# A change to a kernel

A Trainium2 kernel in raw Bass. Each change is traced through the code before it is run; then its result is given, and at the end why.

## The inputs

The reference program's inputs, by name, type and shape:

~~~text
x: float32 [32, 32, 512]
ctx_1024: float32 [32, 257, 512]
mask_Bx1xS2_if1: int32 [32, 1, 257]
L0_xattn_Wq: float32 [512, 512]
L0_xattn_bq: float32 [512]
L0_xattn_Wk: float32 [512, 512]
L0_xattn_bk: float32 [512]
L0_xattn_Wv: float32 [512, 512]
L0_xattn_bv: float32 [512]
L0_xattn_Wo: float32 [512, 512]
L0_xattn_bo: float32 [512]
L0_attn_qkv_weights: float32 [512, 1536]
L0_ffn_q_w: float32 [512, 512]
L0_ffn_q_b: float32 [512]
L0_ffn_k_w: float32 [512, 256]
L0_ffn_k_b: float32 [256]
L0_ffn_v_w: float32 [512, 256]
L0_ffn_v_b: float32 [256]
L0_ffn_o_w: float32 [512, 512]
L0_ffn_o_b: float32 [512]
L0_ffn_router_w: float32 [512, 8]
L0_ffn_router_b: float32 [8]
L0_ffn_w1: float32 [8, 512, 1024]
L0_ffn_b1: float32 [8, 1024]
L0_ffn_w2: float32 [8, 1024, 512]
L0_ffn_b2: float32 [8, 512]
L1_attn_Wq: float32 [2, 128, 512]
L1_attn_Wk: float32 [128, 512]
L1_attn_Wv: float32 [128, 512]
L1_attn_Wo: float32 [512, 256]
L1_ffn_router_w: float32 [8, 512]
L1_ffn_w1: float32 [8, 512, 2048]
L1_ffn_w2: float32 [8, 2048, 512]
~~~

## The kernel

This version passes the check below. Parts that the changes do not touch are left out, as marked.

~~~python
from contextlib import ExitStack
import numpy as np
import concourse.bass as bass
from concourse import mybir
F32 = mybir.dt.float32
F32R = mybir.dt.float32r
I32 = mybir.dt.int32
U32 = mybir.dt.uint32
ALU = mybir.AluOpType
ACT = mybir.ActivationFunctionType
X = mybir.AxisListType.X
ds = bass.ds
P = 128
B, S, D = 32, 32, 512
# ... lines 15 to 18 left out
NB = P // S
SL = 4
H, DH = 16, 32
G = 4
LAT, KPH = 256, 16
E = 8
ST = 2 * B * S // P + E - 1
F0, F1 = 1024, 2048
HS = 128
# ... lines 28 to 39 left out
def tables():
# ... lines 41 to 47 left out
    theta = np.float32(10000.0) ** (np.float32(-2.0) * np.arange(0, HS, 2, dtype=np.float32) / np.float32(HS))
# ... lines 49 to 75 left out
class Core:
    def __init__(self, nc, ctx, A):
        self.nc, self.A = nc, A
        self.sb = lambda name, shape, dt=F32: ctx.enter_context(nc.sbuf_tensor(name, shape, dt))
        self.x = self.sb("x", [P, T, D])
        self.rows = self.sb("rows", [P, T, D])
# ... lines 82 to 88 left out
        dram = lambda name, rows: nc.dram_tensor(name, [rows, D], F32, kind="Internal").ap()
        self.rows_out = dram("rows_out", (T + 1) * P)
        self.sums = [dram(f"sums{n}", (T + 1) * P) for n in range(2)]
        self.v_last = nc.dram_tensor("v_last", [B, D], F32, kind="Internal").ap()
# ... lines 93 to 95 left out
def phase_cross0(nc, core):
# ... lines 97 to 100 left out
    with ExitStack() as ctx:
        sb = lambda name, shape, dt=F32: ctx.enter_context(nc.sbuf_tensor("c0_" + name, shape, dt))
        sem = semaphores(nc, ctx, "c0_")
        pb = lambda name, banks: ctx.enter_context(nc.psum_tensor("c0_" + name, [P, banks, 512], F32))
        wq, wo = sb("wq", [P, K, D]), sb("wo", [P, K, D])
        wk, wv = core.rows[:, 0:K, :], core.rows[:, K:2 * K, :]
        wkh, wkl, wvh, wvl = (sb(n, [P, K, D], F32R) for n in ("wkh", "wkl", "wvh", "wvl"))
        zero = sb("zero", [P, D])
        bq, bk = sb("bq", [P, G]), sb("bk", [P, G])
        bv, bo = sb("bv", [P, D]), sb("bo", [P, D])
# ... lines 111 to 118 left out
        xn = sb("xn", [P, D])
# ... lines 120 to 122 left out
        v = sb("v", [P, 2, 2, D])
        vlast = sb("vlast", [B, D])
# ... lines 125 to 129 left out
        o = sb("o", [P, D])
        oT = sb("oT", [P, K, P])
        KV = pb("KV", 3)
        SC = pb("SC", 2)
# ... lines 134 to 170 left out
        def _(sp):
# ... lines 172 to 204 left out
            for spare in (core.rows_out, *core.sums):
# ... lines 206 to 256 left out
        def _(dve):
# ... lines 258 to 296 left out
            dve.tensor_tensor(klast[:].rearrange("p b g -> p g b"), SC[:, 0, 0:G * B].rearrange("p (g b) -> p g b", g=G),
# ... lines 298 to 307 left out
            def tile(j, first=False, last=False):
# ... lines 309 to 313 left out
                for b in range(NB):
                    i, s = NB * j + b, b % 2
                    more = not (last and b == NB - 1)
                    for hf in range(2):
                        heads = slice(2 * hf, 2 * hf + 2)
                        dve.drain()
                        dve.wait_ge(scores_ready, 2 * i + hf + 1)
                        dve.scalar_tensor_tensor(sm[:, s, heads, :], SC[:, :, 0:SK], float(DH) ** -0.5,
# ... lines 322 to 324 left out
                        dve.tensor_reduce(nmax[:, s, heads], sm[:, s, heads, :], X, ALU.max, negate=True)\
# ... lines 326 to 360 left out
        def _(act):
# ... lines 362 to 365 left out
            def copy_t(out, u, bank):
                act.wait_ge(t_ready, u)
                act.activation(out, TB[:, bank, 0:out.free_size()], ACT.Copy).then_inc(t_free[bank], 1)
            def high_ctx(r, loads, slot, e):
                act.wait_ge(ctx_in[r], 16 * loads)
                act.activation(ctxh[:, slot, :, e, :], raw[:, r], ACT.Copy).then_inc(ctx_high, 1)
            act.wait_ge(wk_in, 16)
            act.activation(wkh[:], wk, ACT.Copy).then_inc(w_high, 1)
# ... lines 374 to 376 left out
            act.activation(wvh[:], wv, ACT.Copy).then_inc(w_high, 1)
# ... lines 378 to 410 left out
        def _(pe):
            def free(bank, v):
# ... lines 413 to 418 left out
            def make_q(v):
                free(0, v)
# ... lines 421 to 435 left out
            def scores(i, b, hf):
                pe.wait_ge(masked, 2 * i + hf + 1)
                pe.sem_inc(scores_begun, 1)
                for g in range(G):
                    for r in range(2 * hf, 2 * hf + 2):
                        rows = slice(S * r, S * r + S)
                        op = pe.matmul(SC[S * g:S * g + S, r % 2, 0:SK], qT[rows, g, b, :], kT[rows, b // 2, b % 2, g, :],
# ... lines 443 to 458 left out
            for g in range(G):
                for k in range(K):
                    op = pe.matmul(SC[:, 0, B * g:B * g + B], wk[:, k, P * g:P * g + P], lastT[:, k, :],
# ... lines 462 to 467 left out
            def turn(j, n):
                free(n % 2, USES // 2 * j + n // 2)
# ... lines 470 to 475 left out
            def output(j, n):
                turn(j, n)
                free(0, USES // 2 * j + (n - 1) // 2 + 1)
# ... lines 479 to 486 left out
            def tile(j, first=False, last=False):
                for b in range(NB):
                    i, s = NB * j + b, b % 2
                    slot = (b // 2 + 1) % 2
                    keys, values = not (last and b >= 2), not (last and b == NB - 1)
# ... lines 492 to 516 left out
                    if values:
# ... lines 518 to 526 left out
                    if values:
# ... lines 528 to 547 left out
def phase_self0(nc, core):
    A, x, tab = core.A, core.x, core.tab
    with ExitStack() as ctx:
# ... lines 551 to 554 left out
        CHUNKS = ("Q", "K", "V", "LQK", "LV", "OUT")
        DEEP = {c: K for c in CHUNKS} | {"OUT": 2}
        WIDE = {c: D for c in CHUNKS} | {"LV": LAT}
        raw = {c: sb("raw" + c, [P, DEEP[c], WIDE[c]]) for c in CHUNKS}
        high = {c: sb("high" + c, [P, DEEP[c], WIDE[c]], F32R) for c in CHUNKS}
        low = {c: sb("low" + c, [P, DEEP[c], WIDE[c]], F32R) for c in CHUNKS}
        latb, latob = sb("latb", [P, LC]), sb("latob", [P, D])
# ... lines 562 to 564 left out
        xn = [sb(f"xn{n}", [P, D]) for n in range(2)]
        xh, xl = ([sb(f"{a}{n}", [P, K, P], F32R) for n in range(2)] for a in ("xh", "xl"))
        qT, kn, vn = sb("qT", [P, H, 32]), sb("kn", [P, D]), sb("vn", [P, D])
# ... lines 568 to 575 left out
        SC = [ctx.enter_context(nc.psum_tensor(f"s0_SC{n}", [P, 512], F32)) for n in range(2)]
        PV = ctx.enter_context(nc.psum_tensor("s0_PV", [P, 512], F32))
        PIECES = {c: K if c in "QKV" else 1 for c in CHUNKS}
        chunk_in = {c: [sem(f"in{c}{i}") for i in range(PIECES[c])] for c in CHUNKS}
        chunk_high, chunk_low = {c: sem("high" + c) for c in CHUNKS}, {c: sem("low" + c) for c in CHUNKS}
        biases_in, mhalf_set, rows_stored = sem("biases_in"), sem("mhalf_set"), sem("rows_stored")
        var_ready, rstd_ready, xn_ready, xh_ready = ([sem(f"{a}{n}") for n in range(2)] for a in ("var_ready", "rstd_ready", "xn_ready", "xh_ready"))
        made, free = ([sem(f"{a}{n}") for n in range(5)] for a in ("made", "free"))
# ... lines 584 to 590 left out
        BANK = {"Q": 0, "K": 1, "V": 2, "XT1": 3, "LQK": 4, "LV": 0, "AOT": 1, "XT0": 2, "OUT": 3, "LG": 1, "ROWST": 4}
        ORDER = (("Q", 0), ("K", 0), ("V", 0), ("XT1", 1), ("LQK", 1), ("AOT", 2), ("XT0", -1), ("LV", 1), ("OUT", 2), ("LG", 4), ("ROWST", 3))
        LAST_ORDERS = {T + 1: (("LG", 4), ("ROWST", 3), ("AOT", 2), ("LG", 3), ("OUT", 2)), T + 2: (("ROWST", 3), ("LG", 3))}
        PERIODS = range(-1, T + 1)
        place, counts = {}, [0] * 5
        for j in range(-1, T + 3):
            for name, lag in LAST_ORDERS.get(j, ORDER):
                if 0 <= j - lag < T:
                    counts[BANK[name]] += 1
                    place[name, j - lag] = (BANK[name], counts[BANK[name]])
        def bank(name, t):
            return R[:, place[name, t][0], :]
        def wait_made(eng, name, t):
            eng.wait_ge(made[place[name, t][0]], place[name, t][1])
        def wait_read(eng, name, t):
            eng.wait_ge(free[place[name, t][0]], place[name, t][1])
        def piece(a, c, i):
            return a[c][:, i:i + 1, :] if PIECES[c] > 1 else a[c][:]
        def is_tile(t):
            return 0 <= t < T
        block = ctx.enter_context(nc.Block())
        @block.sync
        def _(sp):
            for c in ("Q", "K", "V"):
                n = "QKV".index(c)
                for k in range(K):
                    sp.dma_start(raw[c][:, k, :], A["wqkv"][P * k:P * k + P, D * n:D * n + D]).then_inc(chunk_in[c][k], 16)
# ... lines 618 to 629 left out
        def _(pool):
# ... lines 631 to 636 left out
            def low_chunk(c):
                pool.wait_ge(chunk_high[c], 1)
                pool.tensor_tensor(piece(low, c, 0), piece(raw, c, 0), piece(high, c, 0).bitcast(F32), ALU.subtract).then_inc(chunk_low[c], 1)
# ... lines 640 to 650 left out
        def _(dve):
            by_head = lambda a: a.rearrange("p (h k) -> p h k", h=H)
            flat = lambda a: a.rearrange("p h k -> p (h k)")
# ... lines 654 to 667 left out
            def low_x(n, t):
                dve.wait_ge(xh_ready[n], t + 1)
                dve.tensor_tensor(xl[n][:].rearrange("p k n -> p (k n)"), bank(f"XT{n}", t),
                                  xh[n][:].rearrange("p k n -> p (k n)").bitcast(F32), ALU.subtract)\
                   .then_inc(free[place[f"XT{n}", t][0]], 1)
            def low_chunk(c, first=0, last=K):
                for i in range(first, last):
                    dve.wait_ge(chunk_high[c], i + 1)
                    dve.tensor_tensor(piece(low, c, i), piece(raw, c, i), piece(high, c, i).bitcast(F32), ALU.subtract)\
                       .then_inc(chunk_low[c], 1)
            def add_heads(t):
                dve.wait_ge(pv_made[0], t + 1)
                dve.drain()
                dve.tensor_tensor(hm[:], by_head(PV[:]), ri[0][:].unsqueeze(2).to_broadcast([P, H, DH]), ALU.mult).then_inc(heads_read, 1)
                dve.drain()
                dve.tensor_tensor(x[:, t, :], x[:, t, :], flat(hm[:]), ALU.add)
                variance(1, t)
            def query_T(t):
                wait_made(dve, "Q", t)
                dve.transpose(flat(qT[:]), bank("Q", t)).then_inc(free[place["Q", t][0]], 1)
            def latent_heads(t):
                dve.wait_ge(pv_made[1], t + 1)
                dve.drain()
                dve.tensor_tensor(ao[:].rearrange("p (h k) -> p h k", h=H), PV[:, 0:LAT].rearrange("p (h k) -> p h k", h=H),
                                  ri[1][:].unsqueeze(2).to_broadcast([P, H, KPH]), ALU.mult).then_inc(ao_ready, 1)
            def latent_query_key(t):
# ... lines 694 to 699 left out
                dve.tensor_tensor(lkn[:], bank("LQK", t)[:, LAT:2 * LAT], latb[:, LAT:2 * LAT], ALU.add)\
                   .then_inc(free[place["LQK", t][0]], 1)
                dve.drain()
                dve.transpose(flat(lqT[:]), flat(qpad[:]))
                dve.transpose(lkT[:], lkn[:]).then_inc(lqT_ready, 1)
            def latent_value(t):
                wait_made(dve, "LV", t)
                dve.tensor_tensor(lvn[:], bank("LV", t)[:, 0:LAT], latb[:, 2 * LAT:LC], ALU.add).then_inc(free[place["LV", t][0]], 1)
            def shift0(t):
                dve.wait_ge(sc_made[0], t + 1)
                dve.scalar_tensor_tensor(sm[0][:], by_head(SC[0][:]), float(DH) ** -0.5,
# ... lines 711 to 715 left out
            def shift1(t):
                dve.wait_ge(sc_made[1], t + 1)
                dve.tensor_reduce(nm[1][:], by_head(SC[1][:]), X, ALU.max, negate=True)
                dve.drain()
                dve.tensor_tensor(sm[1][:], by_head(SC[1][:]), nm[1][:].unsqueeze(2).to_broadcast([P, H, S]), ALU.add)\
                   .then_inc(shifted[1], 1)
            def exps(n, t):
                dve.wait_ge(exp_done[n], t + 1)
                dve.transpose(flat(pT[n][:]), flat(sm[n][:])).then_inc(pT_ready[n], 1)
# ... lines 725 to 727 left out
            def low_ao(t):
                dve.wait_ge(aoh_ready, t + 1)
                dve.tensor_tensor(aol[:].rearrange("p k n -> p (k n)"), bank("AOT", t)[:, 0:LAT],
                                  aoh[:].rearrange("p k n -> p (k n)").bitcast(F32), ALU.subtract).then_inc(free[place["AOT", t][0]], 1)
            def output(t):
                wait_made(dve, "OUT", t)
                dve.tensor_tensor(core.rows[:, t, :], bank("OUT", t), latob[:], ALU.add).then_inc(free[place["OUT", t][0]], 1)
            def logits(t):
                wait_made(dve, "LG", t)
                dve.tensor_tensor(lg[:, t, :], bank("LG", t)[:, 0:E], rb[:], ALU.add).then_inc(free[place["LG", t][0]], 1)
            for j in PERIODS:
# ... lines 739 to 777 left out
                if is_tile(j - 4):
                    logits(j - 4)
                if is_tile(j - 1):
                    exps(1, j - 1)
            logits(T - 3)
            latent_heads(T - 1)
            low_ao(T - 1)
            logits(T - 2)
            output(T - 1)
            logits(T - 1)
# ... lines 788 to 799 left out
        def _(act):
            def high_chunk(c, first=0, last=None):
                for i in range(first, last or PIECES[c]):
                    act.wait_ge(chunk_in[c][i], 16)
                    act.activation(piece(high, c, i), piece(raw, c, i), ACT.Copy).then_inc(chunk_high[c], 1)
            def copy(name, t, out):
                wait_made(act, name, t)
                act.activation(out, bank(name, t), ACT.Copy).then_inc(free[place[name, t][0]], 1)
            def high_x(n, t):
                wait_made(act, f"XT{n}", t)
                act.activation(xh[n][:].rearrange("p k n -> p (k n)"), bank(f"XT{n}", t), ACT.Copy).then_inc(xh_ready[n], 1)
            def high_ao(t):
                wait_made(act, "AOT", t)
                act.activation(aoh[:].rearrange("p k n -> p (k n)"), bank("AOT", t)[:, 0:LAT], ACT.Copy).then_inc(aoh_ready, 1)
# ... lines 814 to 816 left out
            def rows_T(t):
                wait_made(act, "ROWST", t)
                act.activation(rowsT[:].rearrange("p k n -> p (k n)"), bank("ROWST", t), ACT.Copy).then_inc(free[place["ROWST", t][0]], 1)
            for j in PERIODS:
                if is_tile(j):
                    if j == 0:
                        high_chunk("V")
                    copy("K", j, kn[:])
                    copy("V", j, vn[:])
# ... lines 826 to 843 left out
                if is_tile(j - 3):
                    rows_T(j - 3)
            rows_T(T - 2)
            high_ao(T - 1)
            rows_T(T - 1)
# ... lines 849 to 851 left out
        def _(pe):
            def open_bank(name, t):
                b, n = place[name, t]
                if n > 1:
                    pe.wait_ge(free[b], n - 1)
            def transposes(name, t, src, count):
# ... lines 858 to 860 left out
                op.then_inc(made[place[name, t][0]], 1)
            def project(name, t, i, x_high, x_low, low_ready):
# ... lines 863 to 869 left out
                if i < 2 * deep:
                    op = pe.matmul(out, x_high[:, i // 2, :], (low, high)[i % 2][name][:, i // 2, :], start=(i == 0), stop=False)
                else:
                    op = pe.matmul(out, x_low[:, i - 2 * deep, :], high[name][:, i - 2 * deep, :], start=False, stop=(i == 3 * deep - 1))
                if i == 3 * deep - 1:
                    op.then_inc(made[place[name, t][0]], 1)
            def self_project(name, t, i):
                if name == "Q" and i == 0:
                    pe.wait_ge(xh_ready[0], t + 1)
                project(name, t, i, xh[0], xl[0], lambda: wait_read(pe, "XT0", t))
            def latent_project(name, t, i):
                if name == "LQK" and i == 0:
                    pe.wait_ge(xh_ready[1], t + 1)
                project(name, t, i, xh[1], xl[1], lambda: wait_read(pe, "XT1", t))
# ... lines 884 to 887 left out
            def heads(out, w, h, lhs, rhs, done):
                for b in range(NB):
                    rows = slice(S * b, S * b + S)
                    op = pe.matmul(out[rows, w * h:w * h + w], lhs[rows, h, :], rhs(rows), start=(h == 0), stop=(h == H - 1),
                                   skip_group_check=True)
                if h == H - 1:
                    op.then_inc(done, 1)
            def scores(t, h):
# ... lines 896 to 900 left out
                heads(SC[0], 32, h, qT, lambda rows: kn[rows, 32 * h:32 * h + 32], sc_made[0])
            def sums(t, h):
                if h == 0:
                    wait_read(pe, "V", t)
                    pe.wait_ge(pT_ready[0], t + 1)
                    if t > 1:
                        pe.wait_ge(ao_ready, t - 1)
                heads(PV, 32, h, pT[0], lambda rows: vn[rows, 32 * h:32 * h + 32], pv_made[0])
            def latent_scores(t, h):
# ... lines 910 to 913 left out
                heads(SC[1], 32, h, lqT, lambda rows: lkT[rows, 32 * (h // 2):32 * (h // 2) + 32], sc_made[1])
            def latent_sums(t, h):
# ... lines 916 to 919 left out
                heads(PV, KPH, h, pT[1], lambda rows: lvn[rows, KPH * h:KPH * h + KPH], pv_made[1])
            def logits(t):
                open_bank("LG", t)
                wait_read(pe, "ROWST", t)
                for k in range(K):
                    op = pe.matmul(bank("LG", t)[:, 0:E], rowsT[:, k, :], rw[:, k, :], start=(k == 0), stop=(k == K - 1))
                op.then_inc(made[place["LG", t][0]], 1)
            def rows_T(t):
                wait_read(pe, "OUT", t)
                transposes("ROWST", t, core.rows[:, t, :], K)
# ... lines 930 to 932 left out
            def x_T(n, t):
                pe.wait_ge(xn_ready[n], t + 1)
                transposes(f"XT{n}", t, xn[n], K)
            for j in PERIODS:
# ... lines 937 to 939 left out
                if is_tile(j - 1):
                    for h in range(H):
                        sums(j - 1, h)
# ... lines 943 to 951 left out
                if is_tile(j - 1):
                    x_T(1, j - 1)
# ... lines 954 to 961 left out
                if is_tile(j + 1):
                    x_T(0, j + 1)
# ... lines 964 to 972 left out
                if is_tile(j - 4):
                    if j == 4:
                        pe.wait_ge(biases_in, BIASES)
                    logits(j - 4)
                if is_tile(j - 3):
                    rows_T(j - 3)
            logits(T - 3)
            rows_T(T - 2)
# ... lines 981 to 983 left out
            logits(T - 2)
            for i in range(6):
                out_project(T - 1, i)
            rows_T(T - 1)
            logits(T - 1)
def phase_mixture(nc, core, n, F, biased, eps, scale, prefetch=None, out=None):
# ... lines 990 to 997 left out
    with ExitStack() as ctx:
# ... lines 999 to 1014 left out
        if biased:
            b1 = sb("b1", [P, E, NF])
            b2, b2r = sb("b2", [3 * 32, D]), sb("b2r", [3 * 32, D], F32R)
# ... lines 1018 to 1020 left out
        w2h, w2l = sb("w2h", [P, NF, D], F32R), sb("w2l", [P, NF, D], F32R)
# ... lines 1022 to 1027 left out
        values = hl if n else sb("values", [P, 2 * T, 3 * ST + 1], F32R)
        lane_hot = (hh[:, 0:T, :], hh[:, T:2 * T, :]) if n else (hh[:, 0:T, :], hl[:, 0:T, :])
        tile_hot = core.rows[:, 7, 0:2 * T * ST].rearrange("p (i m) -> p i m", m=ST)
        row_told, gate_told = values[:, 0:2 * T, 0:ST + 1], values[:, 0:2 * T, ST + 1:3 * ST + 1]
        token_hot = w1l[:, 0, 0:T * P].rearrange("p (t n) -> p t n", n=P)
        yh, yl = w1h[:, 0, 0:D], w1h[:, 1, 0:D]
# ... lines 1034 to 1087 left out
        def _(sp):
# ... lines 1089 to 1093 left out
            def loads(e, first):
                for q in range(PIECES):
# ... lines 1096 to 1103 left out
                    if first and q == RING - 1:
                        sp.dma_start(core.sums[n][0:T * P, :].rearrange("(t p) d -> p t d", p=P), x[:]).then_inc(sums_set, 16)
# ... lines 1106 to 1111 left out
            for t in range(T):
                sp.dma_start(x[:, t, :], core.sums[n][P * t:P * t + P, :]).then_inc(x_in[t], 16)
# ... lines 1114 to 1119 left out
        def _(dve):
# ... lines 1121 to 1215 left out
            def splits(e, first):
                if not first:
                    before = dve.value_load(core.tiles_before[0:1, ds(e, 1)], min_val=0, max_val=ST)
                for q in range(PIECES):
                    is_w1, c, k = piece(q)
                    if is_w1:
                        high, low = (w[:, k:k + 2, 512 * c:512 * c + 512] for w in (w1h, w1l))
                    else:
                        high, low = (w[:, 4 * c + k:4 * c + k + 2, :] for w in (w2h, w2l))
# ... lines 1225 to 1229 left out
                    else:
                        dve.tensor_copy(high, stage[:, q % RING])
                        dve.drain()
                    dve.tensor_tensor(low, stage[:, q % RING], high.bitcast(F32), ALU.subtract).then_inc(split, 1)
# ... lines 1234 to 1259 left out
        def _(pool):
# ... lines 1261 to 1270 left out
            def scatter(m):
# ... lines 1272 to 1276 left out
                pool.indirect_dma_start(core.sums[n], bass.IndirectOffsetOnAxis(ap=core.row_of[:, m:m + 1], axis=0),
# ... lines 1278 to 1305 left out
        def _(act):
            def high_x(m):
                act.wait_ge(xT_made, m + 1)
                act.activation(xh[:].rearrange("p k n -> p (k n)"), XP[:, 0, :], ACT.Copy).then_inc(xh_made, 1)
            def copy_x(m):
                act.wait_ge(xT_made, m + 1)
                act.activation(xf, XP[:, 0, :], ACT.Copy).then_inc(xf_made, 1)
            def ahead(m, c, e):
# ... lines 1314 to 1316 left out
                act.activation(h[c % 2], HP[:, c % 2, :], ACT.Copy).then_inc(h_copied, 1)
                if opens_next(m, c):
                    high_x(m + 1)
            def middle(m, c, e):
# ... lines 1321 to 1330 left out
                act.activation(hh[:, 4 * c:4 * c + 4, :].rearrange("p k n -> p (k n)"), g[c % 2], ACT.Copy).then_inc(hh_made, 1)
            def end(m, c, e):
                if c == NC - 1 and isinstance(m, int) and m == ST - 1:
                    act.wait_ge(token_hot_made, 1)
                    act.wait_ge(y_part, NC * m + 2 * NC)
                    act.activation(yh, YP[:, 0, :], ACT.Copy, scale=core.gate_of[:, m:m + 1]).then_inc(yh_made, 1)
                elif c == NC - 1:
# ... lines 1338 to 1341 left out
                    act.activation(y, YP[:, 0, :], ACT.Copy, scale=core.gate_of[:, ds(m, 1)]).then_inc(y_copied, 1)
            act.sem_inc(y_copied, 1)
            for q in range(RING):
                is_w1, c, k = piece(q)
                act.wait_ge(piece_in[q], 16)
                act.activation(w1h[:, k:k + 2, 512 * c:512 * c + 512], stage[:, q], ACT.Copy).then_inc(first_high, 1)
            if biased:
                for c in range(2):
                    act.wait_ge(mixT_made, c + 1)
                    act.activation(mixT[:, 4 * c:4 * c + 4, :].rearrange("p t n -> p (t n)"), TP[0:96, c, :], ACT.Copy)\
# ... lines 1352 to 1358 left out
        def _(pe):
            flat = lambda a: a.rearrange("p t e -> p (t e)")
            pe.wait_ge(picked, 1)
            pe.matmul(RP[:, 0, 0:TE + E], tab("before"), flat(scan[0][:, 4:4 + T + 1, :]), start=True, stop=False)
            pe.wait_ge(scanned, 1)
            pe.matmul(RP[:, 0, 0:TE + E], tab("ones"), flat(scan[3][:, 3:3 + T + 1, :]), start=False, stop=True).then_inc(counted, 1)
# ... lines 1365 to 1378 left out
            def rows_T(m):
                pe.wait_ge(rows_in, 16 * m + 16)
                for k in range(K):
                    op = pe.transpose(XP[:, 0, P * k:P * k + P], xg[:, P * k:P * k + P], tab("ident"))
                op.then_inc(xT_made, 1)
            def ahead(m, c, e):
                if opens_next(m, c):
                    rows_T(m + 1)
# ... lines 1387 to 1424 left out
            rows_T(0)
# ... lines 1426 to 1439 left out
class ContextInputs:
    def __init__(self, nc, ctx, A):
# ... lines 1442 to 1444 left out
        self.wqkv, self.wo, self.rw = sb("wqkv", [P, K, 4 * HS]), sb("wo", [P, 2, D]), sb("rw", [P, K, E])
        self.ctxl = sb("ctxl", [3 * B, D])
# ... lines 1447 to 1452 left out
    def load(self, sp):
        for t, a in ((self.wqkv, "wqkv1"), (self.wo, "wo1"), (self.rw, "rw1")):
            sp.dma_start(t[:], self.A[a].rearrange("(k p) n -> p k n", p=P)).then_inc(self.weights_in, 16)
        for i in range(3):
            sp.dma_start(self.ctxl[B * i:B * i + B, :], self.A["ctx"].rearrange("b k d -> b (k d)")[:, (SK - 1) * D:SK * D])\
# ... lines 1458 to 1461 left out
def phase_layer1(nc, core, inputs):
    A, x, tab = core.A, core.x, core.tab
    with ExitStack() as ctx:
        sb = lambda name, shape, dt=F32: ctx.enter_context(nc.sbuf_tensor("l1_" + name, shape, dt))
        sem = semaphores(nc, ctx, "l1_")
        W3 = 3 * HS
        FAR_T, FAR_N = 3, 3
        flat = lambda a: a.rearrange("p k n -> p (k n)")
# ... lines 1470 to 1472 left out
        ctxn = [sb(f"ctxn{n}", [P, NB, 2, D]) for n in range(FAR_N)]
        mhalf = sb("mhalf", [P, 1])
        stats, mv, veps, rstd = ([sb(f"{a}{n}", [P, w]) for n in range(3)] for a, w in (("stats", 6), ("mv", 2), ("veps", 1), ("rstd", 1)))
        wqkvh, wqkvl, woh, wol = (sb(n, shape, F32R) for n, shape in (("wqkvh", [P, K, 4 * HS]), ("wqkvl", [P, K, 4 * HS]),
                                                                     ("woh", [P, 2, D]), ("wol", [P, 2, D])))
        xn, xT0 = [sb(f"xn{n}", [P, D]) for n in range(2)], sb("xT0", [P, K, P])
# ... lines 1479 to 1481 left out
        lastT, ctxl3 = sb("lastT", [3 * B, P], F32R), sb("ctxl3", [3 * B, D], F32R)
        fm, fs, fi, ex = sb("fm", [P, 1]), sb("fs", [P, 1]), sb("fi", [P, 1]), sb("ex", [P, D])
        t1, t2, r = sb("t1", [P, W3]), sb("t2", [P, W3]), sb("r", [P, W3])
        v = [sb(f"v{n}", [P, HS]) for n in range(2)]
        rT, sm, pT = sb("rT", [P, 3, P]), sb("sm", [P, 2, P]), sb("pT", [P, 2, P])
        nm, rs, ri = sb("nm", [P, 2]), sb("rs", [P, 2]), sb("ri", [P, 2])
        o, rowsT = sb("o", [P, 2, HS]), sb("rowsT", [P, K, P])
        oh, ol = sb("oh", [P, 2, P], F32R), sb("ol", [P, 2, P], F32R)
        lg, lmax, lsum, linv = sb("lg", [P, T, E]), sb("lmax", [P, T]), sb("lsum", [P, T]), sb("linv", [P, T])
        R = ctx.enter_context(nc.psum_tensor("l1_R", [P, 8, 512], F32))
        weights_in = inputs.weights_in
        WEIGHTS = 16 * 6
        ctxT_in, ctxn_in = [sem(f"ctxT_in{t}") for t in range(T)], [sem(f"ctxn_in{t}") for t in range(T)]
        mhalf_set, rows_stored = sem("mhalf_set"), sem("rows_stored")
        var_ready, rstd_ready, xn_ready = ([sem(f"{a}{n}") for n in range(3)] for a in ("var_ready", "rstd_ready", "xn_ready"))
        made, free = ([sem(f"{a}{n}") for n in range(8)] for a in ("made", "free"))
        lsl_ready, fmax, fexp, r_made, shifted, exp_done = (
# ... lines 1499 to 1512 stand in the diff
                if 0 <= j - lag < (EARLY if name in ("ROWST", "LG") else T)]
        for name, t in uses + list(TAIL):
            b = (0 if t > EARLY and t % 2 == 0 else 5) if name in ("ROWST", "LG") else BANK[name]
            counts[b] += 1
            place[name, t] = (b, counts[b])
        def bank(name, t):
            return R[:, place[name, t][0], :]
        def wait_made(eng, name, t):
            eng.wait_ge(made[place[name, t][0]], place[name, t][1])
        def wait_read(eng, name, t):
            eng.wait_ge(free[place[name, t][0]], place[name, t][1])
        def is_tile(t):
            return 0 <= t < T
        block = ctx.enter_context(nc.Block())
        @block.sync
        def _(sp):
# ... lines 1529 to 1540 left out
            for t in range(T - FAR_T):
                wait_made(sp, "LS", t)
                load_ctxT(t + FAR_T)
                wait_made(sp, "LO", t)
# ... lines 1545 to 1550 left out
        def _(pool):
# ... lines 1552 to 1557 left out
            for j in PERIODS:
                if j == 0:
# ... lines 1560 to 1563 left out
                    for i, (low, raw, high) in enumerate(((wqkvl, wqkv, wqkvh), (wol, wo, woh))):
                        pool.wait_ge(w_high, i + 2)
                        pool.tensor_tensor(low[:], raw[:], high[:].bitcast(F32), ALU.subtract).then_inc(w_low, 1)
# ... lines 1567 to 1575 left out
        def _(dve):
# ... lines 1577 to 1586 left out
            def norm0(t):
                variance(0, t)
                if t > 0:
                    wait_made(dve, "XT0", t - 1)
                normed(0, t, xn[0][:])
            def low_x(t):
                dve.wait_ge(xh_ready, t + 1)
                dve.tensor_tensor(flat(xl[:]), bank("XT1", t), flat(xh[:]).bitcast(F32), ALU.subtract).then_inc(free[place["XT1", t][0]], 1)
            def low_o(t):
                dve.wait_ge(oh_ready, t + 1)
                dve.tensor_tensor(flat(ol[:]), bank("OT", t)[:, 0:2 * P], flat(oh[:]).bitcast(F32), ALU.subtract)\
                   .then_inc(free[place["OT", t][0]], 1)
            def last_score(t):
                wait_read(dve, "LS", t)
# ... lines 1601 to 1609 left out
            def feature_max(t):
                wait_made(dve, "LO", t)
                dve.tensor_reduce(fm[:], bank("LO", t), X, ALU.max, negate=True).then_inc(fmax, 1)
            def feature_softmax(t):
                dve.wait_ge(fexp, t + 1)
                dve.reciprocal(fi[:], fs[:])
                dve.drain()
                dve.scalar_tensor_tensor(x[:, t, :], ex[:], fi[:, 0:1], x[:, t, :], ALU.mult, ALU.add)
                variance(1, t)
            def rotate(t):
                wait_made(dve, "QKV", t)
                q = bank("QKV", t)[:, 0:W3]
                pair = lambda a: a.rearrange("p (h i c) -> p h i c", h=3, c=2)
                wide = lambda name: tab(name).rearrange("p (i c) -> p i c", c=2).unsqueeze(1)
                dve.tensor_tensor(t1[:].rearrange("p (h i) -> p h i", h=3), q.rearrange("p (h i) -> p h i", h=3),
                                  tab("cos").unsqueeze(1).to_broadcast([P, 3, HS]), ALU.mult)
                for c in range(2):
                    dve.tensor_tensor(pair(t2[:])[:, :, :, c], pair(q)[:, :, :, 1 - c],
# ... lines 1628 to 1634 stand in the diff
                                         tab("block_causal").unsqueeze(1).to_broadcast([P, 2, P]), ALU.mult, ALU.add)\
                   .then_inc(free[place["SC", t][0]], 1)
                dve.drain()
                dve.tensor_reduce(nm[:], sm[:], X, ALU.max, negate=True).then_inc(shifted, 1)
            def heads(t):
                dve.wait_ge(exp_done, t + 1)
                dve.reciprocal(ri[:], rs[:])
                wait_made(dve, "PV", t)
                dve.drain()
                dve.tensor_tensor(o[:], bank("PV", t)[:, 0:2 * HS].rearrange("p (h c) -> p h c", h=2),
                                  ri[:].unsqueeze(2).to_broadcast([P, 2, HS]), ALU.mult).then_inc(free[place["PV", t][0]], 1)
            def add_output(t):
                wait_made(dve, "WO", t)
                dve.tensor_tensor(x[:, t, :], x[:, t, :], bank("WO", t), ALU.add).then_inc(free[place["WO", t][0]], 1)
            def logits(t):
                wait_made(dve, "LG", t)
                dve.tensor_copy(lg[:, t, :], bank("LG", t)[:, 0:E]).then_inc(free[place["LG", t][0]], 1)
            norm0(0)
            for j in PERIODS:
                if is_tile(j - 3):
                    add_output(j - 3)
                if is_tile(j):
# ... lines 1657 to 1675 stand in the diff
                    logits(j - 3)
                if is_tile(j - 1):
                    softmax(j - 1)
                if is_tile(j):
# ... lines 1680 to 1703 stand in the diff
            dve.tensor_reduce(lmax[:], lg[:], X, ALU.max, negate=True)
            dve.drain()
            dve.tensor_tensor(lg[:], lg[:], wide8(lmax), ALU.add).then_inc(lshift, 1)
            dve.wait_ge(lexp, 1)
            dve.tensor_reduce(lsum[:], lg[:], X, ALU.add)
            dve.drain()
            dve.reciprocal(linv[:], lsum[:])
            dve.drain()
            dve.tensor_tensor(core.probs[:], lg[:], wide8(linv), ALU.mult)
        @block.scalar
        def _(act):
            def copy(name, t, out, w):
                wait_made(act, name, t)
                act.activation(out, bank(name, t)[:, 0:w], ACT.Copy).then_inc(free[place[name, t][0]], 1)
            def high(name, t, out, w, ready):
                wait_made(act, name, t)
                act.activation(out, bank(name, t)[:, 0:w], ACT.Copy).then_inc(ready, 1)
            def scores(t):
                wait_made(act, "LS", t)
                act.activation(ls[:], bank("LS", t)[:, 0:SK], ACT.Copy, scale=float(D) ** -0.5).then_inc(free[place["LS", t][0]], 1)
            def scores_T(t):
                wait_made(act, "LT", t)
                act.activation(lastT[:], bank("LT", t)[0:3 * B, 2 * P:3 * P], ACT.Copy)
                act.activation(flat(lT[:]), bank("LT", t)[:, 0:2 * P], ACT.Copy).then_inc(free[place["LT", t][0]], 1)
            def feature_exp(t):
                act.wait_ge(fmax, t + 1)
                act.activation(ex[:], bank("LO", t), ACT.Exp, bias=fm[:, 0:1], accum_out=fs[:, 0:1]).then_inc(free[place["LO", t][0]], 1)
                act.drain()
                act.sem_inc(fexp, 1)
            def exps(t):
                act.wait_ge(shifted, t + 1)
                for hd in range(2):
                    act.activation(sm[:, hd, :], sm[:, hd, :], ACT.Exp, bias=nm[:, hd:hd + 1], accum_out=rs[:, hd:hd + 1])
                act.drain()
# ... lines 1738 to 1752 stand in the diff
                    act.wait_ge(weights_in, WEIGHTS)
                    act.activation(ctxl3[:], ctxl[:], ACT.Copy).then_inc(w_high, 1)
# ... lines 1755 to 1780 stand in the diff
        @block.tensor
        def _(pe):
            def open_bank(name, t):
                b, n = place[name, t]
                if n > 1:
                    pe.wait_ge(free[b], n - 1)
            def done(name, t, op):
                op.then_inc(made[place[name, t][0]], 1)
            def transposes(name, t, src, count):
                open_bank(name, t)
                for k in range(count):
                    op = pe.transpose(bank(name, t)[:, P * k:P * k + P], src[:, P * k:P * k + P], tab("ident"))
# ... lines 1793 to 1807 left out
            def x_T(n, t):
                pe.wait_ge(xn_ready[n], t + 1)
                transposes(f"XT{n}", t, xn[n], K)
            def scores(t):
                open_bank("LS", t)
                wait_read(pe, "XT0", t)
# ... lines 1814 to 1818 left out
                for k in range(K):
                    for b in range(NB):
                        rows = slice(S * b, S * b + S)
                        op = pe.matmul(bank("LS", t)[rows, 0:SK], xT0[:, k, rows], ctxT[t % FAR_T][:, b, k, 0:SK],
                                       start=(k == 0), stop=(k == K - 1))
                done("LS", t, op)
            def scores_T(t):
                open_bank("LT", t)
                wait_read(pe, "LS", t)
                for k in range(2):
                    pe.transpose(bank("LT", t)[:, P * k:P * k + P], ls[:, P * k:P * k + P], tab("ident"))
                pe.wait_ge(lsl_ready, t + 1)
                done("LT", t, pe.transpose(bank("LT", t)[0:3 * B, 2 * P:3 * P], lsl[:], tab("ident")))
            def linear(t):
                open_bank("LO", t)
                wait_read(pe, "LT", t)
                if t == 0:
                    pe.wait_ge(last_split, 1)
                pe.matmul(bank("LO", t), lastT[:], ctxl3[:], start=True, stop=True, skip_group_check=True)
                pe.wait_ge(ctxn_in[t], 16 * NB)
                for k in range(2):
                    for b in range(NB):
                        rows = slice(S * b, S * b + S)
                        op = pe.matmul(bank("LO", t)[rows, :], lT[:, k, rows], ctxn[t % FAR_N][:, b, k, :], start=False, stop=(k == 1),
                                       skip_group_check=True)
                done("LO", t, op)
            def qkv(t):
# ... lines 1846 to 1848 left out
                split_product("QKV", t, (xh, xl), (wqkvh, wqkvl), K, "XT1")
            def rotated_T(t):
                pe.wait_ge(r_made, t + 1)
                transposes("RT", t, r, 3)
            def head_scores(t):
                open_bank("SC", t)
                wait_read(pe, "RT", t)
                for hd in range(2):
                    op = pe.matmul(bank("SC", t)[:, P * hd:P * hd + P], rT[:, hd, :], rT[:, 2, :], start=True, stop=True)
                done("SC", t, op)
            def exps_T(t):
                pe.wait_ge(exp_done, t + 1)
                transposes("PTT", t, flat(sm[:]), 2)
            def sums(t):
                open_bank("PV", t)
                wait_read(pe, "PTT", t)
                wait_read(pe, "QKV", t)
                for hd in range(2):
                    op = pe.matmul(bank("PV", t)[:, HS * hd:HS * hd + HS], pT[:, hd, :], v[t % 2][:], start=True, stop=True)
                done("PV", t, op)
            def heads_T(t):
                wait_read(pe, "PV", t)
                transposes("OT", t, flat(o[:]), 2)
            def out(t):
                pe.wait_ge(oh_ready, t + 1)
                if t == 0:
                    pe.wait_ge(w_low, 2)
                split_product("WO", t, (oh, ol), (woh, wol), 2, "OT")
            def rows_T(t):
                pe.wait_ge(xn_ready[2], t + 1)
                transposes("ROWST", t, core.rows[:, t, :], K)
            def logits(t):
                wait_read(pe, "ROWST", t)
                product("LG", t, [rowsT[:, k, :] for k in range(K)], [rw[:, k, :] for k in range(K)], E)
# ... lines 1883 to 1934 stand in the diff
    with ExitStack() as ctx:
        core = Core(nc, ctx, A)
        phase_cross0(nc, core)
        if stop >= 1:
            phase_self0(nc, core)
        if stop >= 2:
            with ExitStack() as early:
                inputs = ContextInputs(nc, early, A)
                phase_mixture(nc, core, 0, F0, True, 1e-8, 0.3, prefetch=inputs.load)
                if stop >= 3:
                    phase_layer1(nc, core, inputs)
        if stop >= 5:
# ... lines 1947 to 1957 left out
def layout(**inputs):
# ... lines 1959 to 1962 left out
    ctxT = np.zeros((B, D, SKP), ctx.dtype)
    ctxT[:, :, :SK] = ctx.transpose(0, 2, 1)
    heads = lambda w: w.reshape(w.shape[:-1] + (H, DH))[..., :KPH].reshape(w.shape[:-1] + (LAT,))
    d = {
        "tables": tables(),
        "x": c(a["x"].reshape(B * S, D)),
# ... lines 1969 to 1976 left out
        "lat_w": c(np.concatenate([heads(a["L0_ffn_q_w"]), a["L0_ffn_k_w"], a["L0_ffn_v_w"]], axis=1)),
        "lat_b": c(np.concatenate([heads(a["L0_ffn_q_b"]), a["L0_ffn_k_b"], a["L0_ffn_v_b"]])),
# ... lines 1979 to 1981 left out
        "wqkv1": c(np.concatenate([a["L1_attn_Wq"].reshape(2 * HS, D), a["L1_attn_Wk"], a["L1_attn_Wv"]], axis=0).T),
# ... lines 1983 to 1987 left out
def kernel(**inputs):
# ... lines 1989 to 1993 left out
    out = nc.dram_tensor("out", (B, S, D), F32, kind="ExternalOutput").ap()
# ... lines 1995 to 1997 left out
~~~

## The check

Each version is built for the chip and then run in the instruction-level simulator with its race detector on. The run must end, and the outputs must be finite and agree with the reference within bounds. A version can fail by a data race, a semaphore race, a deadlock, NaN or inf, wrong values, a read of memory that it has not written, or a refusal by the build. The simulator fills memory that was never written with NaN and refuses most reads of bytes that still belong to an earlier tile.

## Change 1, to the kernel above

~~~diff
--- before.py
+++ after.py
@@ -1499,14 +1499,14 @@
             sem(a) for a in ("lsl_ready", "fmax", "fexp", "r_made", "shifted", "exp_done"))
         lshift, lexp = sem("lshift"), sem("lexp")
         w_high, w_low, xh_ready, oh_ready, last_split = (sem(a) for a in ("w_high", "w_low", "xh_ready", "oh_ready", "last_split"))
-        BANK = {"LS": 0, "XT1": 1, "PTT": 2, "LT": 3, "XT0": 4, "QKV": 6, "PV": 2, "LO": 7, "OT": 1,
-                "RT": 3, "SC": 4, "WO": 6}
-        ORDER = (("LS", 0), ("XT1", 1), ("PTT", 2), ("XT0", -1), ("LT", 0), ("QKV", 1), ("ROWST", 3), ("PV", 2), ("LO", 0),
-                 ("OT", 2), ("RT", 1), ("LG", 3), ("WO", 2), ("SC", 1))
+        BANK = {"LS": 0, "XT0": 7, "XT1": 1, "PTT": 2, "LT": 3, "PV": 2, "QKV": 6, "OT": 1, "LO": 7,
+                "RT": 3, "WO": 6, "SC": 4}
+        ORDER = (("LS", 0), ("XT0", -1), ("XT1", 1), ("PTT", 2), ("LT", 0), ("PV", 2), ("QKV", 1), ("ROWST", 3), ("OT", 2),
+                 ("LO", 0), ("RT", 1), ("WO", 2), ("LG", 3), ("SC", 1))
         EARLY = 3
-        TAIL = (("XT1", 7), ("PTT", 6), ("ROWST", 3), ("QKV", 7), ("PV", 6), ("LG", 3), ("RT", 7), ("OT", 6), ("ROWST", 4),
-                ("SC", 7), ("WO", 6), ("LG", 4), ("PTT", 7), ("ROWST", 5), ("PV", 7), ("LG", 5), ("OT", 7), ("WO", 7),
-                ("ROWST", 6), ("LG", 6), ("ROWST", 7), ("LG", 7))
+        TAIL = (("XT1", 7), ("PTT", 6), ("ROWST", 3), ("PV", 6), ("QKV", 7), ("OT", 6), ("LG", 3), ("RT", 7), ("WO", 6),
+                ("ROWST", 4), ("SC", 7), ("LG", 4), ("ROWST", 5), ("PTT", 7), ("LG", 5), ("PV", 7), ("ROWST", 6), ("OT", 7),
+                ("LG", 6), ("WO", 7), ("ROWST", 7), ("LG", 7))
         PERIODS = range(-1, T)
         place, counts = {}, [0] * 8
         uses = [(name, j - lag) for j in PERIODS for name, lag in ORDER
@@ -1628,7 +1628,6 @@
                                       wide("sin")[:, :, :, c].to_broadcast([P, 3, HS // 2]), ALU.mult)
                 dve.drain()
                 dve.tensor_tensor(r[:], t1[:], t2[:], ALU.add).then_inc(r_made, 1)
-                dve.tensor_copy(v[t % 2][:], bank("QKV", t)[:, W3:W3 + HS]).then_inc(free[place["QKV", t][0]], 1)
             def softmax(t):
                 wait_made(dve, "SC", t)
                 dve.scalar_tensor_tensor(sm[:], bank("SC", t)[:, 0:2 * P].rearrange("p (h k) -> p h k", h=2), float(HS) ** -0.5,
@@ -1657,19 +1656,19 @@
                     last_score(j)
                 if is_tile(j - 1):
                     low_x(j - 1)
+                if is_tile(j - 2):
+                    heads(j - 2)
                 if is_tile(j - 3):
                     variance(2, j - 3)
                     normed(2, j - 3, core.rows[:, j - 3, :])
+                if is_tile(j - 1):
+                    rotate(j - 1)
+                if is_tile(j - 2):
+                    low_o(j - 2)
+                if is_tile(j):
+                    feature_max(j)
                 if is_tile(j + 2):
                     norm0(j + 2)
-                if is_tile(j - 1):
-                    rotate(j - 1)
-                if is_tile(j - 2):
-                    heads(j - 2)
-                if is_tile(j):
-                    feature_max(j)
-                if is_tile(j - 2):
-                    low_o(j - 2)
                 if is_tile(j):
                     feature_softmax(j)
                 if 0 <= j - 3 < EARLY:
@@ -1680,24 +1679,24 @@
                     normed(1, j, xn[1][:])
             add_output(5)
             low_x(7)
+            heads(6)
             variance(2, 5)
             normed(2, 5, core.rows[:, 5, :])
             rotate(7)
-            heads(6)
+            low_o(6)
             logits(3)
-            low_o(6)
             softmax(7)
             add_output(6)
+            logits(4)
             variance(2, 6)
             normed(2, 6, core.rows[:, 6, :])
-            logits(4)
+            logits(5)
             heads(7)
-            logits(5)
             low_o(7)
+            logits(6)
             add_output(7)
             variance(2, 7)
             normed(2, 7, core.rows[:, 7, :])
-            logits(6)
             logits(7)
             wide8 = lambda a: a[:].unsqueeze(2).to_broadcast([P, T, E])
             dve.drain()
@@ -1738,15 +1737,18 @@
                 act.sem_inc(exp_done, 1)
             def rows_T(t):
                 copy("ROWST", t, flat(rowsT[:]), D)
+            def values(t):
+                wait_made(act, "QKV", t)
+                act.activation(v[t % 2][:], bank("QKV", t)[:, W3:W3 + HS], ACT.Copy).then_inc(free[place["QKV", t][0]], 1)
             for j in PERIODS:
                 if is_tile(j):
                     scores(j)
+                if is_tile(j + 1):
+                    copy("XT0", j + 1, flat(xT0[:]), D)
                 if is_tile(j - 1):
                     high("XT1", j - 1, flat(xh[:]), D, xh_ready)
                 if is_tile(j - 2):
                     copy("PTT", j - 2, flat(pT[:]), 2 * P)
-                if is_tile(j + 1):
-                    copy("XT0", j + 1, flat(xT0[:]), D)
                 if is_tile(j):
                     scores_T(j)
                 if j == -1:
@@ -1755,26 +1757,30 @@
                 if j == 0:
                     act.activation(flat(wqkvh[:]), flat(wqkv[:]), ACT.Copy).then_inc(w_high, 1)
                     act.activation(flat(woh[:]), flat(wo[:]), ACT.Copy).then_inc(w_high, 1)
+                if is_tile(j - 1):
+                    values(j - 1)
                 if 0 <= j - 3 < EARLY:
                     rows_T(j - 3)
                 if is_tile(j - 2):
                     high("OT", j - 2, flat(oh[:]), 2 * P, oh_ready)
+                if is_tile(j - 1):
+                    copy("RT", j - 1, flat(rT[:]), W3)
                 if is_tile(j):
                     feature_exp(j)
                 if is_tile(j - 1):
-                    copy("RT", j - 1, flat(rT[:]), W3)
                     exps(j - 1)
             high("XT1", 7, flat(xh[:]), D, xh_ready)
             copy("PTT", 6, flat(pT[:]), 2 * P)
             rows_T(3)
+            values(7)
+            high("OT", 6, flat(oh[:]), 2 * P, oh_ready)
             copy("RT", 7, flat(rT[:]), W3)
-            high("OT", 6, flat(oh[:]), 2 * P, oh_ready)
             rows_T(4)
             exps(7)
+            rows_T(5)
             copy("PTT", 7, flat(pT[:]), 2 * P)
-            rows_T(5)
+            rows_T(6)
             high("OT", 7, flat(oh[:]), 2 * P, oh_ready)
-            rows_T(6)
             rows_T(7)
             act.wait_ge(lshift, 1)
             act.activation(lg[:], lg[:], ACT.Exp).then_inc(lexp, 1)
@@ -1883,52 +1889,52 @@
             for j in PERIODS:
                 if is_tile(j):
                     scores(j)
+                if is_tile(j + 1):
+                    x_T(0, j + 1)
                 if is_tile(j - 1):
                     x_T(1, j - 1)
                 if is_tile(j - 2):
                     exps_T(j - 2)
-                if is_tile(j + 1):
-                    x_T(0, j + 1)
                 if is_tile(j):
                     scores_T(j)
+                if is_tile(j - 2):
+                    sums(j - 2)
                 if is_tile(j - 1):
                     qkv(j - 1)
                 if 0 <= j - 3 < EARLY:
                     rows_T(j - 3)
                 if is_tile(j - 2):
-                    sums(j - 2)
+                    heads_T(j - 2)
                 if is_tile(j):
                     linear(j)
+                if is_tile(j - 1):
+                    rotated_T(j - 1)
                 if is_tile(j - 2):
-                    heads_T(j - 2)
-                if is_tile(j - 1):
-                    rotated_T(j - 1)
+                    out(j - 2)
                 if 0 <= j - 3 < EARLY:
                     logits(j - 3)
-                if is_tile(j - 2):
-                    out(j - 2)
                 if is_tile(j - 1):
                     head_scores(j - 1)
             x_T(1, 7)
             exps_T(6)
             rows_T(3)
+            sums(6)
             qkv(7)
-            sums(6)
+            heads_T(6)
             logits(3)
             rotated_T(7)
-            heads_T(6)
+            out(6)
             rows_T(4)
             head_scores(7)
-            out(6)
             logits(4)
+            rows_T(5)
             exps_T(7)
-            rows_T(5)
+            logits(5)
             sums(7)
-            logits(5)
+            rows_T(6)
             heads_T(7)
+            logits(6)
             out(7)
-            rows_T(6)
-            logits(6)
             rows_T(7)
             logits(7)
 def build(nc, A, out, stop=5):
~~~

### Trace

1. The hunks in order.
- `BANK`: XT0 moves from bank 4 to bank 7, beside LO. Bank 4 keeps SC only. `ORDER` and `TAIL` are permuted.
- `rotate`: the DVE copy of `v`, with its `free` increment for QKV, is removed.
- DVE loop: `heads(j-2)` moves ahead of `variance(2, j-3)`; `rotate`, `low_o` and `feature_max` now precede `norm0(j+2)`.
- DVE tail: heads, low_o and logits are permuted.
- ACT: new `values(t)` reads QKV columns 384..511, writes `v[t % 2]` and increments `free[6]`. The XT0 and RT copies move, and the tail is permuted.
- PE: the loop and tail are permuted.

2. Does the table match PE's issue order? `ORDER` gives LS j, XT0 j+1, XT1 j-1, PTT j-2, LT j, PV j-2, QKV j-1, ROWST j-3, OT j-2, LO j, RT j-1, WO j-2, LG j-3, SC j-1. The PE loop has the same fourteen in the same order. The tail reads XT1 7, PTT 6, ROWST 3, PV 6, QKV 7, OT 6, LG 3, RT 7, WO 6, ROWST 4, SC 7, LG 4, ROWST 5, PTT 7, LG 5, PV 7, ROWST 6, OT 7, LG 6, WO 7, ROWST 7, LG 7, and the calls match it one for one. The counts are right.

3. Bank 7. XT0(0) is use 1 (j=-1), XT0(1) use 2, LO(0) use 3, XT0(2) use 4, and LO(7) the last. Each opening waits for `free[7]` at n-1. ACT gives every increment, through `copy("XT0")` or `feature_exp`. At j=3, `x_T(0, 4)` waits for `feature_exp(2)`, which ACT issues in the previous period. No cycle appears.

4. Can `xT0` be overwritten while `scores(j)` reads it? ACT's `copy("XT0", j + 1)` waits for transposes that PE issues after those matmuls. The Trainium skill's TensorE page says matmuls complete in program order, so `wait_made` closes this.

5. A middle trip, j=4, for deadlock.
- PE PV(2) needs the PTT(2) copy and `free` of QKV(2), which is given at j=3.
- QKV(3) needs `low_x(3)`, which DVE issues before `heads(2)`, and `add_output(1)`, which is at the top.
- DVE `heads(2)` needs PV(2), which PE issues before QKV(3).
- `rows_T(1)` needs `normed(2, 1)`, which stands before `rotate(3)`.
- OT(2) needs `heads(2)`. ACT takes `values(3)`, `rows_T(1)`, OT(2), RT(3), in PE's order of production.
- DVE `low_o(2)` needs `oh_ready`; `feature_max(4)` needs LO(4), whose LT copy ACT made earlier.
- `feature_softmax(4)` needs `feature_exp(4)`, which follows the RT(3) copy; PE issues RT(3) after LO(4) and `r_made`. `logits(1)` and `softmax(3)` come last on DVE, as LG(1) and SC(3) do on PE.

First trips: at j=-1 `norm0(1)` waits for XT0(0), fed by `norm0(0)`. At j=1 `values(0)` waits for the first QKV. No cycle. The relative order of variance calls (2, 0, 1) is unchanged, so the partly omitted Pool loop meets the same order.

6. Tail. ROWST(4) and (6) use bank 0, the others bank 5. ROWST(5) waits for LG(3), read by `logits(3)` before `softmax(7)`. `softmax(7)` needs SC(7), after WO(6), which needs `low_o(6)`, already issued. ROWST(6) needs `normed(2, 6)`, after `logits(4)`, whose LG(4) precedes it on PE. `heads(7)` needs PV(7), after LG(5). `low_o(7)` precedes `logits(6)` as OT(7) precedes LG(6). It runs through to LG(7). `rowsT` is safe: each logits(t) precedes ROWST(t+1) on PE.

7. SBUF reuse. `v[1]` at `values(7)` was last read by `sums(5)`, before QKV(7) on PE. `sums(7)` waits for `free` of QKV(7), now completed by ACT after the write. `pT` at PTT(7) follows `sums(6)`; `o` at `heads(7)` follows `heads_T(6)`; `oh` at OT(7) follows `out(6)`. `sm` at `softmax(7)` is written after `heads(6)` waited for PV(6), which followed `exps_T(6)`. These close.

8. Bank 6, write after read. `free[6]` no longer says that DVE has finished with QKV. Can WO overwrite it early? `rotate` reads `q` into `t1` and `t2`, drains, then increments `r_made`. PE runs `rotated_T(j - 1)`, with `pe.wait_ge(r_made, t + 1)`, before `out(j - 2)`; the tail has `rotated_T(7)` before `out(6)`. WO therefore waits for both readers. Closed.

9. Bank 6, reader against reader. ACT's `values(t)` does `wait_made(act, "QKV", t)` and reads `bank("QKV", t)[:, W3:W3 + HS]` over all partitions. DVE's `rotate(t)` does `wait_made(dve, "QKV", t)` and reads columns 0..383 of the same 2 KiB bank in three instructions. Does anything order them? `values` waits for neither `r_made` nor another DVE signal of that tile, and `rotate` does not wait for `free[6]`. Both are released by one increment of `made[6]`. At t=0, j=1, ACT has passed `scores_T(1)` and DVE has passed `low_x(0)` with no heads or variance(2) work, so both can stand at this wait.

10. Do disjoint columns help? The skill's PSUM page says any two engines on one bank and quadrant collide, ScalarE read with VectorE read included, even at disjoint columns; colliding reads can return wrong data. Before the change, DVE made both reads in queue order. The other printed double readers in this phase are ordered: `low_x` waits for `xh_ready`, `low_o` for `oh_ready`, `feature_exp` for `fmax`. This pair has no such edge. Whether the race detector counts two reads is not settled by a printed line.

11. Legality: `values` writes F32 SBUF from PSUM on ScalarE, which may read PSUM, and `v` is allocated F32. No space grows.

12. Weighing: allocation, deadlock, reuse and overwrite all close. The one open place is the unordered ACT and DVE read of bank 6, present for each of eight tiles. It is a PSUM bank conflict by the memory's rules. The forecast is a report of that conflict, with real doubt, since an address-only detector would let the version pass.

Verdict before the run: it fails with a data race (chance of passing: 47 in 100).

### Result

The version failed with a data race.

~~~text
PsumBankConflict: PSUM bank conflict (core 0): Activation READ(l1_R) and the earlier DVE READ(l1_R) both use PSUM bank 6, partitions 0-31, and nothing orders them: the earlier instruction is DVE instruction #1017 and engine Activation is only synchronized with DVE instructions through #1014.
Prior Instruction I-8540 : DVE TensorTensor out=[dt.float32@l1_t2_set+1:[[384, 128], [2, 192]]] in=[dt.float32@l1_R_set+3072:[[4096, 128], [2, 192]], dt.float32@table_set+801:[[1319, 128], [0, 3], [2, 64]]] op=AluOpType.mult 
Current Instruction I-9013 : ACT Activation wait:S[l1_made6]>=1 out=[dt.float32@l1_v0_set:[[128, 128], [1, 128]]] in=[dt.float32@l1_R_set+3456:[[4096, 128], [1, 128]], 0, 1, 0] func=ActivationFunctionType.Copy  update:S[l1_free6]++1
~~~

## Trying a fix

Step 9 already found it: DVE #1017 (I-8540) is a multiply of `rotate` into `t2`, and ACT I-9013 is the copy of `values` into v0, waiting only for `made6` at 1. The new copy needs DVE's reads finished, which `r_made` signals.

~~~diff
--- before.py
+++ after.py
@@ -1740,4 +1740,5 @@
             def values(t):
                 wait_made(act, "QKV", t)
+                act.wait_ge(r_made, t + 1)
                 act.activation(v[t % 2][:], bank("QKV", t)[:, W3:W3 + HS], ACT.Copy).then_inc(free[place["QKV", t][0]], 1)
             for j in PERIODS:
~~~

`r_made` follows a drain behind all three reads of bank 6, so `values` starts after them, and `free[6]` again speaks for both readers. The new risk is a cycle: before `rotate(t)` DVE needs only the XT1 high copy, the PTT copy and earlier-period work, all ahead of `values(t)` on ACT. Tile 7 in the tail has the same order. Left-out Pool lines and a hidden second conflict leave a modest doubt. Chance of passing: 88 in 100.

The patched version passed the check.

The pass confirms that the `r_made` edge orders the two readers without a deadlock; the patched version was not run on a chip. The patch cures the fault and keeps the move to ACT. It gives up overlap of the copy with `rotate`'s closing add. The forecast's "needs only" is false: `last_score(j)` also waits for the LS read by ACT's `scores(j)`, which is ahead of `values`.

## Why change 1 failed

Two engines reading one PSUM bank and quadrant need an order between them, as the Trainium skill's PSUM page has it: ScalarE-read with VectorE-read was measured there as `PSUM_COLLISION` with mostly wrong data. Before the change, DVE's own queue kept these reads apart. On a chip, harm would come whenever the reads overlap (this kernel on a chip: not run).

The trace in hindsight. The forecast was right, and by the true cause. Steps 9 and 10 decided it.

Step 5 has a false claim, "`logits(1)` and `softmax(3)` come last on DVE": `normed(1, j, xn[1][:])` follows them in the period, at j=4 `normed(1, 4, ...)`. It is harmless, since `x_T(1, 4)` comes at j=5.

The doubt in steps 10 and 12, whether two reads count, is settled: the message names READ against READ, on disjoint columns. Step 5 rested partly on the left-out Pool loop. Its finding of no deadlock agrees with the patched version, which keeps the same tables and PE order.

To carry over. When a PSUM read moves from one engine to another, list every read of that bank by another engine on the same quadrant, and find what orders the two engines' reads: a wait, direct or through a third engine. A shared wait on the producer is no such edge, and disjoint columns do not replace one.
